# A change to a kernel

A Trainium2 kernel in Tile. Each change is traced through the code before it is run; then its result is given, and at the end why.

## The inputs

The reference program's inputs, by name, type and shape:

~~~text
x: float32 [32, 512, 128]
adj: float32 [32, 512, 512]
L0_gnn_W: float32 [128, 128]
L0_gnn_b: float32 [128]
L1_gnn_W_in: float32 [128, 128]
L1_gnn_b_in: float32 [128]
L1_gnn_W_out: float32 [128, 128]
L1_gnn_b_out: float32 [128]
L1_gnn_W_node: float32 [128, 128]
L1_gnn_b_node: float32 [128]
L1_gnn_W_upd: float32 [128, 384]
L1_gnn_b_upd: float32 [128]
L2_gnn_ws0: float32 [128, 128]
L2_gnn_bs0: float32 [128]
L2_gnn_wd0: float32 [128, 128]
L2_gnn_bd0: float32 [128]
L2_gnn_wn0: float32 [128, 128]
L2_gnn_bn0: float32 [128]
L2_gnn_wu0: float32 [384, 128]
L2_gnn_bu0: float32 [128]
L2_gnn_ws1: float32 [128, 128]
L2_gnn_bs1: float32 [128]
L2_gnn_wd1: float32 [128, 128]
L2_gnn_bd1: float32 [128]
L2_gnn_wn1: float32 [128, 128]
L2_gnn_bn1: float32 [128]
L2_gnn_wu1: float32 [384, 128]
L2_gnn_bu1: float32 [128]
L2_gnn_ws2: float32 [256, 128]
L2_gnn_bs2: float32 [128]
L2_gnn_wd2: float32 [256, 128]
L2_gnn_bd2: float32 [128]
L2_gnn_wn2: float32 [256, 128]
L2_gnn_bn2: float32 [128]
L2_gnn_wu2: float32 [384, 128]
L2_gnn_bu2: float32 [128]
L2_gnn_ws3: float32 [384, 128]
L2_gnn_bs3: float32 [128]
L2_gnn_wd3: float32 [384, 128]
L2_gnn_bd3: float32 [128]
L2_gnn_wn3: float32 [384, 128]
L2_gnn_bn3: float32 [128]
L2_gnn_wu3: float32 [384, 128]
L2_gnn_bu3: float32 [128]
L3_gnn_W_msg: float32 [128, 128]
L3_gnn_b_msg: float32 [128]
L3_gnn_W_ih: float32 [384, 128]
L3_gnn_b_ih: float32 [384]
L3_gnn_W_hh: float32 [384, 128]
L3_gnn_b_hh: float32 [384]
~~~

## The kernel

This version passes the check below. Lines that stand in the diff are not repeated here, as marked.

~~~python
# ... lines 1 to 5 stand in the diff
import concourse.tile as tile
from concourse import mybir
from concourse._compat import with_exitstack
from concourse.bass_utils import run_bass_kernel_spmd
from concourse.masks import make_identity
F32 = mybir.dt.float32
AF = mybir.ActivationFunctionType
ALU = mybir.AluOpType
AX = mybir.AxisListType
P = 128
B, N, D = 32, 512, 128
NC = N // P
LN_EPS = 1e-5
# ... lines 19 to 25 stand in the diff
W_L1_UPD = W_L1_NODE + D
W_L2 = []
_at = W_L1_UPD + 3 * D
for _k in L2_CHUNKS:
    W_L2.append((_at, _at + _k * 2 * D))
    _at += _k * 3 * D
W_L3_MSG = _at
W_L3_IH = W_L3_MSG + D
W_L3_HH = W_L3_IH + 3 * D
W_COLS = W_L3_HH + 3 * D
RAW_L2 = []
_at = 0
for _k in L2_CHUNKS:
# ... lines 39 to 54 stand in the diff
    brow: bass.AP,
    out: bass.AP,
):
# ... lines 58 to 361 stand in the diff
        "brow": np.ascontiguousarray(np.concatenate(line)),
    }
    nc = bacc.Bacc("TRN2", target_bir_lowering=False, num_devices=1)
    args = [nc.dram_tensor(f"in_{k}", v.shape, F32, kind="ExternalInput").ap() for k, v in arrays.items()]
    args.append(nc.dram_tensor("out", (B, N, D), F32, kind="ExternalOutput").ap())
    with tile.TileContext(nc) as tc:
        gnn_stack(tc, *args)
    r = run_bass_kernel_spmd(nc, [{f"in_{k}": v for k, v in arrays.items()}], core_ids=[0])
    return r.results[0]["out"]
~~~

## The check

Each version is built for the chip and then run in the instruction-level simulator with its race detector on. The run must end, and the outputs must be finite and agree with the reference within bounds. A version can fail by a data race, a semaphore race, a deadlock, NaN or inf, wrong values, a read of memory that it has not written, or a refusal by the build. The simulator fills memory that was never written with NaN and refuses most reads of bytes that still belong to an earlier tile. Tile gives a tile its slot at its first write; tiles of one tag take their slots in the order in which the code first writes them, while other ready work may be reordered; a deadlock over slots is found when the kernel is built.

## Change 1, to the kernel above

~~~diff
--- before.py
+++ after.py
@@ -1,5 +1,5 @@
+import heapq
 from contextlib import ExitStack
-from itertools import chain
 import numpy as np
 import concourse.bacc as bacc
 import concourse.bass as bass
@@ -19,7 +19,7 @@
 NORM_EPS = 1e-12
 L2_CHUNKS = (1, 1, 2, 3)
 LANES = 2
-LAG = 18
+PERIOD = 72.0
 W_L0 = 0
 W_L1_IO = W_L0 + D
 W_L1_NODE = W_L1_IO + 2 * D
@@ -39,16 +39,137 @@
     RAW_L2.append((_at, _at + _k * 3 * D))
     _at += (_k + 1) * 3 * D
 RAW_COLS = _at
-C_L0, C_L1_NODE, C_L1_UPD, C_L2, C_L3_IH, C_L3_HH = 0, 1, 2, 3, 19, 22
-C_COLS = 25
-R_L1_IO, R_L3_MSG = 0, 2 * D
-R_COLS = 3 * D
+C_L1_NODE, C_L2 = 0, 1
+C_COLS = C_L2 + 4 * len(L2_CHUNKS)
+R_L0, R_L1_IO, R_L1_UPD, R_L3_MSG, R_L3_G, R_L3_HRZ = (k * D for k in (0, 1, 3, 4, 5, 9))
+R_COLS = 11 * D
+class Buf:
+    def __init__(self, plan, name, tag, shape, psum=False):
+        self.plan, self.name, self.tag, self.shape, self.psum = plan, name, tag, shape, psum
+        self.uses = []
+        self.left = 0
+        self.slot = self.old = None
+        self.tile = None
+    def ap(self):
+        if self.tile is None:
+            pool, slot = (self.plan.psum, self.slot) if self.psum else (self.plan.sb, self.slot)
+            tag = f"{'bank' if self.psum else self.tag}_{slot}"
+            self.tile = pool.tile(list(self.shape), F32, name=self.name, tag=tag, bufs=1)
+        return self.tile
+class Op:
+    __slots__ = ("engine", "us", "land", "emit", "after", "next", "waits", "bufs", "batch", "tail", "index", "ready", "key")
+class Plan:
+    BANKS = 8
+    SIGNAL = {"PE": 0.2, "DVE": 0.06, "ACT": 0.06, "POOL": 0.1, "SP": 0.0, "AQ": 0.0}
+    def __init__(self, sb, psum, slots, lane_slots):
+        self.sb, self.psum, self.slots, self.lane_slots = sb, psum, slots, lane_slots
+        self.ops, self.tags = [], {}
+        self.batch = 0
+    def buf(self, tag, shape=(P, N), name=None):
+        slots = self.slots.get(tag)
+        if slots is None:
+            tag, slots = f"{tag}_{self.batch % LANES}", self.lane_slots.get(tag, 1)
+        b = Buf(self, f"{name or tag}_{self.batch}", tag, shape)
+        made = self.tags.setdefault(tag, [])
+        b.slot, b.old = len(made) % slots, made[-slots] if len(made) >= slots else None
+        made.append(b)
+        return b
+    def bank(self, name):
+        return Buf(self, f"ps_{name}_{self.batch}", "bank", (P, N), psum=True)
+    def op(self, engine, us, emit, reads=(), writes=(), land=0.0):
+        o = Op()
+        o.engine, o.us, o.land, o.emit, o.batch = engine, us, land, emit, self.batch
+        o.after, o.next, o.bufs, o.index = {}, [], [], len(self.ops)
+        for group, written in ((reads, False), (writes, True)):
+            for item in group:
+                buf, part = item if isinstance(item, tuple) else (item, None)
+                if written and buf.old is not None:
+                    for other, _, _ in buf.old.uses:
+                        o.after[other] = True
+                for other, p, w in buf.uses:
+                    if (w or written) and other is not o and (part is None or p is None or part & p):
+                        o.after[other] = True
+                buf.uses.append((o, part, written))
+                if buf not in o.bufs:
+                    o.bufs.append(buf)
+        self.ops.append(o)
+        return o
+    def order(self):
+        for o in self.ops:
+            o.waits = len(o.after)
+            for other in o.after:
+                other.next.append(o)
+            for buf in o.bufs:
+                buf.left += 1
+        for o in reversed(self.ops):
+            own = o.us + o.land + self.SIGNAL[o.engine]
+            o.tail = own + max((n.tail for n in o.next if n.batch == o.batch), default=0.0)
+            o.key = (o.batch * PERIOD - o.tail, o.index)
+        engines = {e: [] for e in self.SIGNAL}
+        free = dict.fromkeys(engines, 0.0)
+        banks = list(range(self.BANKS))
+        events = []
+        seq = 0
+        def offer(o, at):
+            nonlocal seq
+            seq += 1
+            heapq.heappush(events, (at, seq, o, "ready"))
+        for o in self.ops:
+            o.ready = 0.0
+            if not o.waits:
+                offer(o, 0.0)
+        done = []
+        while events:
+            now = events[0][0]
+            while events and events[0][0] <= now + 1e-9:
+                _, _, o, what = heapq.heappop(events)
+                if what == "ready":
+                    heapq.heappush(engines[o.engine], (o.key, o))
+                elif what == "end":
+                    for buf in o.bufs:
+                        buf.left -= 1
+                        if buf.psum and not buf.left:
+                            banks.append(buf.slot)
+            for e, queue in engines.items():
+                if free[e] > now + 1e-9 or not queue:
+                    continue
+                held, o = [], None
+                while queue:
+                    item = heapq.heappop(queue)
+                    new = [x for x in item[1].bufs if x.psum and x.slot is None]
+                    if len(new) > len(banks):
+                        held.append(item)
+                        continue
+                    o = item[1]
+                    for x in new:
+                        x.slot = banks.pop(0)
+                    break
+                for item in held:
+                    heapq.heappush(queue, item)
+                if o is None:
+                    continue
+                done.append(o)
+                free[e] = now + o.us
+                seq += 1
+                heapq.heappush(events, (free[e], seq, o, "free"))
+                end = now + o.us + o.land
+                seq += 1
+                heapq.heappush(events, (end + self.SIGNAL[e], seq, o, "end"))
+                for n in o.next:
+                    n.waits -= 1
+                    same = n.engine == e and e not in ("SP", "AQ")
+                    n.ready = max(n.ready, now + o.us if same else end + self.SIGNAL[e])
+                    if not n.waits:
+                        offer(n, n.ready)
+        assert len(done) == len(self.ops), "the plan does not end"
+        return done
 @with_exitstack
 def gnn_stack(
     ctx: ExitStack,
     tc: tile.TileContext,
     x: bass.AP,
     adj: bass.AP,
+    adjt: bass.AP,
     w: bass.AP,
     raw: bass.AP,
     bcol: bass.AP,
@@ -58,304 +179,338 @@
     nc = tc.nc
     const = ctx.enter_context(tc.tile_pool(name="const", bufs=1))
     sb = ctx.enter_context(tc.tile_pool(name="sb", bufs=1))
-    psum = ctx.enter_context(tc.tile_pool(name="psum", bufs=8, space=bass.MemoryType.PSUM))
-    loaded = {}
-    def load(b):
-        lane = b % LANES
-        xt = sb.tile([P, NC, D], F32, name=f"x{b}", tag=f"x_{lane}", bufs=2)
-        nc.sync.dma_start(xt, x[b].rearrange("(c p) d -> p c d", p=P))
-        a = sb.tile([P, NC, N], F32, name=f"a{b}", tag=f"a_{lane}", bufs=2)
-        nc.sync.dma_start(a, adj[b].rearrange("(c p) n -> p c n", p=P))
-        loaded[b] = xt, a
-    load(0)
+    psum = ctx.enter_context(tc.tile_pool(name="psum", bufs=1, space=bass.MemoryType.PSUM))
+    dram = ctx.enter_context(tc.tile_pool(name="dram", bufs=1, space=bass.MemoryType.DRAM))
+    slots = {"x": 3, "a": 2, "aT": 3, "m1": 2, "m2": 2, "bounce": 2, "rows": 2, "sq": 1}
+    lane_slots = {"xr": 2, "h": 1, "t": 2, "agg": 2, "f": 4, "v8": 2, "sc": 2}
+    plan = Plan(sb, psum, slots, lane_slots)
+    plan.dram = dram
     w_sb = const.tile([P, W_COLS], F32, name="w_sb")
     c_sb = const.tile([P, C_COLS], F32, name="c_sb")
     r_sb = const.tile([P, R_COLS], F32, name="r_sb")
-    nc.scalar.dma_start(c_sb, bcol)
-    first, second = W_L2[0][0], W_L3_MSG
-    nc.scalar.dma_start(w_sb[:, :first], w[:, :first])
-    nc.scalar.dma_start(r_sb, bass.AP(tensor=brow.tensor, offset=brow.offset, ap=[[0, P], [1, R_COLS]]))
-    load(1)
-    raws = []
-    for i, tag in enumerate(("m1_1", "m1_1", "a_1", "aT_1")):
-        if i == 1:
-            raws.append(raws[0])
-            continue
-        lo, hi = RAW_L2[i][0], (RAW_L2 + [(RAW_COLS, 0)])[max(i + 1, 2)][0]
-        rt = sb.tile([P, NC, N], F32, name=f"raw{i}", tag=tag, bufs=2 if tag == "a_1" else 1)
-        rt = rt.rearrange("p c n -> p (c n)")
-        nc.scalar.dma_start(rt[:, :hi - lo], raw[:, lo:hi])
-        raws.append((rt, lo))
-    nc.scalar.dma_start(w_sb[:, second:], w[:, first:])
+    rf_sb = const.tile([P, len(L2_CHUNKS) * 2 * D], F32, name="rf_sb")
+    cf_sb = const.tile([P, len(L2_CHUNKS)], F32, name="cf_sb")
     ident = const.tile([P, P], F32, name="ident")
-    make_identity(nc, ident)
-    neg_half = const.tile([P, 3 * NC], F32, name="neg_half")
-    nc.gpsimd.memset(neg_half, -0.5)
-    half_rz = const.tile([P, 2], F32, name="half_rz")
-    nc.vector.tensor_add(half_rz, c_sb[:, C_L3_IH:C_L3_IH + 2], c_sb[:, C_L3_HH:C_L3_HH + 2])
-    nc.vector.tensor_scalar_mul(half_rz, half_rz, 0.5)
+    neg_half = const.tile([P, 2 * NC], F32, name="neg_half")
     def wt(col, n=D):
         return w_sb[:, col:col + n]
-    def bc(col):
-        return c_sb[:, col:col + 1]
-    rf_sb = const.tile([P, len(L2_CHUNKS) * 2 * D], F32, name="rf_sb")
-    cf_sb = const.tile([P, len(L2_CHUNKS)], F32, name="cf_sb")
-    def fold():
+    def along(buf_ap, col, n, reps):
+        return buf_ap[:, None, col:col + n].to_broadcast([P, reps, n])
+    def t_mm(n):
+        return n * 0.00167 + 0.008
+    def t_tt(n):
+        return (n + 140) / 960
+    def t_ts(n):
+        return (n / 2 + 140) / 960
+    def t_act(n, pointers=0):
+        return 0.095 + 0.093 * pointers + n / 1200
+    def op(*args, **kwargs):
+        return plan.op(*args, **kwargs)
+    def const_buf(name, ap):
+        b = Buf(plan, name, name, None)
+        b.tile = ap
+        return b
+    W1, W2F, W3, CS, RS, RF, CF, ID, NH = (const_buf(n, t) for n, t in (
+        ("w1", w_sb), ("w2", w_sb), ("w3", w_sb), ("c_sb", c_sb), ("r_sb", r_sb), ("rf_sb", rf_sb),
+        ("cf_sb", cf_sb), ("ident", ident), ("neg_half", neg_half)))
+    def mm(ps, out_of, lhs, rhs, n, start, stop, reads, part=None):
+        op("PE", t_mm(n), lambda: nc.tensor.matmul(out_of(ps.ap()), lhs(), rhs(), start=start, stop=stop),
+           reads, [(ps, part) if part is not None else ps])
+    def setup():
+        op("POOL", 1.0, lambda: make_identity(nc, ident), [], [ID])
+        op("POOL", 0.2, lambda: nc.gpsimd.memset(neg_half, -0.5), [], [NH])
+        first = W_L2[0][0]
+        op("AQ", 0.1, lambda: nc.scalar.dma_start(c_sb, bcol), [], [CS], land=2.5)
+        op("AQ", 0.1, lambda: nc.scalar.dma_start(w_sb[:, :first], w[:, :first]), [], [W1], land=5)
+        op("AQ", 0.1, lambda: nc.scalar.dma_start(
+            r_sb, bass.AP(tensor=brow.tensor, offset=brow.offset, ap=[[0, P], [1, R_COLS]])), [], [RS], land=8)
+        op("DVE", 0.4, lambda: nc.vector.tensor_add(r_sb[:, R_L3_G:R_L3_G + 2 * D], r_sb[:, R_L3_G:R_L3_G + 2 * D],
+                                                    r_sb[:, R_L3_HRZ:R_L3_HRZ + 2 * D]), [RS], [RS])
+        raws = []
+        for i, tag in ((0, "m1"), (2, "aT"), (3, "m2")):
+            lo, hi = RAW_L2[i][0], RAW_L2[i + 1][0] if i == 2 else RAW_COLS if i == 3 else RAW_L2[2][0]
+            buf = plan.buf(tag, (P, NC, N), name=f"raw{i}")
+            op("AQ", 0.1, lambda buf=buf, lo=lo, hi=hi: nc.scalar.dma_start(
+                buf.ap().rearrange("p c n -> p (c n)")[:, :hi - lo], raw[:, lo:hi]), [], [buf], land=10)
+            raws += [(buf, lo)] * (2 if i == 0 else 1)
+        op("AQ", 0.1, lambda: nc.scalar.dma_start(w_sb[:, W_L3_MSG:], w[:, first:]), [], [W3], land=8)
         def block(i, col):
-            rt, lo = raws[i]
-            return rt[:, col - lo:col - lo + D]
+            buf, lo = raws[i]
+            return buf.ap().rearrange("p c n -> p (c n)")[:, col - lo:col - lo + D]
         for i, (k, (proj, upd)) in enumerate(zip(L2_CHUNKS, RAW_L2, strict=True)):
             part = [0, 2] * k + [1] * k
+            buf = raws[i][0]
             for lo in range(0, 3 * k, NC):
                 n = min(NC, 3 * k - lo)
-                ps = psum.tile([P, N], F32, name=f"ps_fold{i}_{lo}", tag="ps")
+                ps = plan.bank(f"fold{i}_{lo}")
                 for j in range(n):
-                    nc.tensor.matmul(ps[:, j * D:(j + 1) * D], block(i, proj + (lo + j) * D),
-                                     block(i, upd + part[lo + j] * D), start=True, stop=True)
-                nc.vector.tensor_copy(w_sb[:, W_L2[i][0] + lo * D:W_L2[i][0] + (lo + n) * D], ps[:, :n * D])
-            ps = psum.tile([P, N], F32, name=f"ps_foldb{i}", tag="ps")
+                    mm(ps, lambda t, j=j: t[:, j * D:(j + 1) * D],
+                       lambda i=i, c=proj + (lo + j) * D: block(i, c),
+                       lambda i=i, c=upd + part[lo + j] * D: block(i, c), D, True, True, [buf])
+                at = W_L2[i][0] + lo * D
+                op("DVE", t_tt(n * D), lambda ps=ps, n=n, at=at: nc.vector.tensor_copy(
+                    w_sb[:, at:at + n * D], ps.ap()[:, :n * D]), [ps], [W2F])
+            ps = plan.bank(f"foldb{i}")
+            c0 = C_L2 + 4 * i
             for j in range(2):
-                nc.tensor.matmul(ps[:, j * D:(j + 1) * D], c_sb[:, C_L2 + 4 * i + j:C_L2 + 4 * i + j + 1].to_broadcast([P, P]),
-                                 block(i, upd + 2 * j * D), start=True, stop=True)
-            nc.tensor.matmul(ps[:, 2 * D:2 * D + 1], block(i, upd + D), c_sb[:, C_L2 + 4 * i + 2:C_L2 + 4 * i + 3],
-                             start=True, stop=True)
-            nc.vector.tensor_copy(rf_sb[:, i * 2 * D:(i + 1) * 2 * D], ps[:, :2 * D])
-            nc.vector.tensor_add(cf_sb[:, i:i + 1], ps[:, 2 * D:2 * D + 1], c_sb[:, C_L2 + 4 * i + 3:C_L2 + 4 * i + 4])
+                mm(ps, lambda t, j=j: t[:, j * D:(j + 1) * D],
+                   lambda c=c0 + j: c_sb[:, c:c + 1].to_broadcast([P, P]),
+                   lambda i=i, c=upd + 2 * j * D: block(i, c), D, True, True, [buf, CS])
+            if i < 3:
+                mm(ps, lambda t: t[:, 2 * D:2 * D + 1], lambda i=i, c=upd + D: block(i, c),
+                   lambda c=c0 + 2: c_sb[:, c:c + 1], 1, True, True, [buf, CS])
+                op("DVE", 0.2, lambda ps=ps, i=i, c=c0 + 3: nc.vector.tensor_add(
+                    cf_sb[:, i:i + 1], ps.ap()[:, 2 * D:2 * D + 1], c_sb[:, c:c + 1]), [ps, CS], [CF])
+            else:
+                mm(ps, lambda t: t[:, 2 * D:2 * D + 1], lambda i=i, c=upd + D: block(i, c),
+                   lambda c=c0 + 2: c_sb[:, c:c + 1], 1, True, True, [buf, CS])
+                op("DVE", 0.2, lambda ps=ps, i=i, c=c0 + 3: nc.vector.tensor_add(
+                    cf_sb[:, i:i + 1], ps.ap()[:, 2 * D:2 * D + 1], c_sb[:, c:c + 1]), [ps, CS], [CF])
+            op("DVE", t_tt(2 * D), lambda ps=ps, i=i: nc.vector.tensor_copy(
+                rf_sb[:, i * 2 * D:(i + 1) * 2 * D], ps.ap()[:, :2 * D]), [ps], [RF])
     def program(b):
-        lane = b % LANES
-        def t(name, shape=(P, N), bufs=1):
-            return sb.tile(list(shape), F32, name=f"{name}_{b}", tag=f"{name}_{lane}", bufs=bufs)
-        def bank(name):
-            return psum.tile([P, N], F32, name=f"ps_{name}_{b}", tag="ps")
-        def inv_sqrt(dst, src, n):
-            nc.gpsimd.tensor_tensor(dst, src, neg_half[:, :n], op=ALU.pow)
-        xt, a = loaded.pop(b)
-        if b + LANES < B:
-            load(b + LANES)
-        def normed(xin):
-            st = t("bn", (P, NC, nc.vector.BN_STATS_DIM), 2)
-            mv = t("mv", (P, NC, nc.vector.BN_AGGR_DIM), 2)
-            for c in range(NC):
-                nc.vector.bn_stats(st[:, c, :], xin[:, c, :])
-            for c in range(NC):
-                nc.vector.bn_aggr(mv[:, c, :], st[:, c, :])
-            rs = t("rs", (P, 2, NC), 2)
-            nc.vector.tensor_scalar_add(rs[:, 0, :], mv[:, :, 1], LN_EPS)
-            inv_sqrt(rs[:, 1, :], rs[:, 0, :], NC)
-            xh = t("xh", (P, NC, D))
-            for c in range(NC):
-                nc.vector.tensor_scalar(xh[:, c, :], xin[:, c, :], mv[:, c, 0:1], rs[:, 1, c:c + 1],
-                                        op0=ALU.subtract, op1=ALU.mult)
-            return xh
-        def transposed(src):
-            ps = bank("t")
-            for c in range(NC):
-                nc.tensor.transpose(ps[:, c * P:(c + 1) * P], src[:, c * P:(c + 1) * P], ident)
-            return ps
-        def hidden_t(xin, tag):
-            xh = normed(xin)
-            yield
-            ps = transposed(xh.rearrange("p c d -> p (c d)"))
-            hT = t(tag)
-            nc.scalar.activation(hT, ps, AF.Relu)
+        plan.batch = b
+        def buf(tag, shape=(P, N), name=None):
+            return plan.buf(tag, shape, name)
+        def flat(t):
+            return t.ap().rearrange("p c d -> p (c d)")
+        rows_shape = (P, NC, D)
+        xt, a, aT = buf("x", rows_shape), buf("a", (P, NC, N)), buf("aT", (P, NC, N))
+        op("SP", 0.1, lambda: nc.sync.dma_start(xt.ap(), x[b].rearrange("(c p) d -> p c d", p=P)), [], [xt], land=2.8)
+        op("SP", 0.1, lambda: nc.sync.dma_start(a.ap(), adj[b].rearrange("(c p) n -> p c n", p=P)), [], [a], land=5.3)
+        op("SP", 0.1, lambda: nc.sync.dma_start(aT.ap(), adjt[b].rearrange("(c p) n -> p c n", p=P)), [], [aT], land=5.3)
+        def moments(xin, v8):
+            st, mv = buf("bn", (P, NC, nc.vector.BN_STATS_DIM)), buf("mv", (P, NC, nc.vector.BN_AGGR_DIM))
+            for c in range(NC):
+                op("DVE", 0.22, lambda c=c: nc.vector.bn_stats(st.ap()[:, c, :], xin.ap()[:, c, :]), [xin], [(st, {c})])
+            for c in range(NC):
+                op("DVE", 0.09, lambda c=c: nc.vector.bn_aggr(mv.ap()[:, c, :], st.ap()[:, c, :]), [(st, {c})], [(mv, {c})])
+            op("DVE", 0.16, lambda: nc.vector.tensor_scalar_add(v8.ap()[:, 0:NC], mv.ap()[:, :, 1], LN_EPS), [mv], [(v8, {0})])
+            return mv
+        def normed(xin, out_tag, extra=None):
+            v8 = buf("v8", (P, 2 * NC))
+            n = NC
+            mv = moments(xin, v8)
+            if extra:
+                extra(v8)
+                n = 2 * NC
+            inv = buf("sc", (P, 3 * NC))
+            op("POOL", 0.35 + 0.17 * n, lambda: nc.gpsimd.tensor_tensor(inv.ap()[:, :n], v8.ap()[:, :n], neg_half[:, :n], op=ALU.pow),
+               [v8, NH], [(inv, {0})])
+            at = 0
+            if extra:
+                at = 2 * NC
+                op("DVE", 0.16, lambda: nc.vector.tensor_mul(inv.ap()[:, at:at + NC], inv.ap()[:, 0:NC], inv.ap()[:, NC:2 * NC]),
+                   [(inv, {0})], [(inv, {1})])
+            nb = buf("nb", (P, NC))
+            op("DVE", 0.16, lambda: nc.vector.scalar_tensor_tensor(nb.ap(), mv.ap()[:, :, 0], -1.0, inv.ap()[:, at:at + NC],
+                                                                   op0=ALU.mult, op1=ALU.mult), [mv, inv], [nb])
+            h = buf(out_tag, rows_shape)
+            for c in range(NC):
+                op("ACT", t_act(D, 2), lambda c=c: nc.scalar.activation(
+                    h.ap()[:, c, :], xin.ap()[:, c, :], AF.Relu, bias=nb.ap()[:, c:c + 1],
+                    scale=inv.ap()[:, at + c:at + c + 1]), [xin, nb, inv], [(h, {c})])
+            return h, inv
+        def transposed(h, tag, name=None):
+            ps = plan.bank("t")
+            for c in range(NC):
+                op("PE", 0.11, lambda c=c: nc.tensor.transpose(ps.ap()[:, c * P:(c + 1) * P], h.ap()[:, c, :], ident),
+                   [(h, {c}), ID], [(ps, {c})])
+            hT = buf(tag, name=name)
+            op("ACT", t_act(N), lambda: nc.scalar.copy(hT.ap(), ps.ap()), [ps], [hT])
             return hT
-        def residual(xin, yT, last=False):
-            ps = transposed(yT)
-            xo = t("x_out" if last else "x_res", (P, NC, D), 1 if last else 2)
-            nc.vector.tensor_add(xo.rearrange("p c d -> p (c d)"), xin.rearrange("p c d -> p (c d)"), ps)
-            return xo
-        def linear_t(ps, weights, rhs):
-            for k, (wk, rk) in enumerate(zip(weights, rhs, strict=True)):
-                nc.tensor.matmul(ps, wk, rk, start=(k == 0), stop=(k == len(rhs) - 1))
-        def aggregate(ps, feats, m, start=True, stop=True):
-            for c in range(NC):
-                nc.tensor.matmul(ps, feats[:, c, :], m[:, c, :], start=(start and c == 0),
-                                 stop=(stop and c == NC - 1))
-        def paired_rows(tag, nodes, wcols, bias):
-            sd = t(tag, (P, NC, 2 * D))
+        def aggregate(ps, feats, lo, m, start=True, stop=True):
+            for c in range(NC):
+                mm(ps, lambda t: t, lambda c=c: feats.ap()[:, c, lo:lo + D], lambda c=c: m.ap()[:, c, :], N,
+                   start and c == 0, stop and c == NC - 1, [(feats, {c}), m])
+        def linear_t(ps, cols, rhs, wbuf, start=True, stop=True):
+            for k, (col, r) in enumerate(zip(cols, rhs, strict=True)):
+                mm(ps, lambda t: t, lambda col=col: wt(col), lambda r=r: r.ap(), N, start and k == 0,
+                   stop and k == len(rhs) - 1, [r, wbuf])
+        def linear_rows(ps, cols, lhs, wbuf):
+            for c in range(NC):
+                for k, (col, m) in enumerate(zip(cols, lhs, strict=True)):
+                    mm(ps, lambda t, c=c: t[:, c * D:(c + 1) * D], lambda m=m, c=c: m.ap()[:, c * P:(c + 1) * P],
+                       lambda col=col: wt(col), D, k == 0, k == len(lhs) - 1, [m, wbuf])
+        def paired_rows(nodes, wcols, wbuf, bias, bbuf, col):
+            sd = buf("sd", (P, NC, 2 * D))
             for h in range(NC // 2):
-                ps = bank("sd")
+                ps = plan.bank("sd")
                 for j in range(2):
                     c = 2 * h + j
                     for k, nk in enumerate(nodes):
-                        nc.tensor.matmul(ps[:, j * 2 * D:(j + 1) * 2 * D], nk[:, c * P:(c + 1) * P],
-                                         wt(wcols + k * 2 * D, 2 * D), start=(k == 0),
-                                         stop=(k == len(nodes) - 1))
-                nc.vector.tensor_add(sd[:, 2 * h:2 * h + 2, :], ps.rearrange("p (j v) -> p j v", j=2),
-                                     bias[:, None, :].to_broadcast([P, 2, 2 * D]))
+                        mm(ps, lambda t, j=j: t[:, j * 2 * D:(j + 1) * 2 * D],
+                           lambda nk=nk, c=c: nk.ap()[:, c * P:(c + 1) * P],
+                           lambda k=k: wt(wcols + k * 2 * D, 2 * D), 2 * D, k == 0, k == len(nodes) - 1, [nk, wbuf])
+                op("DVE", t_tt(N), lambda ps=ps, h=h: nc.vector.tensor_add(
+                    sd.ap()[:, 2 * h:2 * h + 2, :], ps.ap().rearrange("p (j v) -> p j v", j=2),
+                    along(bias, col, 2 * D, 2)), [ps, bbuf], [(sd, {2 * h, 2 * h + 1})])
             return sd
-        def elu_tail(dst, z, m, e):
-            nc.scalar.activation(e, m, AF.Exp)
-            nc.vector.scalar_tensor_tensor(dst, e, -1.0, z, op0=ALU.add, op1=ALU.max)
-        stat = t("stat", (P, 3 * NC), 2)
-        nc.vector.tensor_reduce(stat[:, 0:NC], a, AX.X, ALU.add)
-        xh = normed(xt)
-        yield
-        aT = t("aT", (P, NC, N))
-        for j in range(NC):
-            ps = bank("aT")
-            for i in range(NC):
-                nc.tensor.transpose(ps[:, i * P:(i + 1) * P], a[:, i, j * P:(j + 1) * P], ident)
-            (nc.vector.tensor_copy if j % 2 else nc.scalar.copy)(aT[:, j, :], ps)
-        sq = t("z")
+        def tt(dst, fn, n, reads, engine="DVE"):
+            op(engine, t_tt(n), fn, reads, [dst])
+        def degree(v8):
+            stat = buf("stat", (P, NC))
+            op("DVE", 2.2, lambda: nc.vector.tensor_reduce(stat.ap(), a.ap(), AX.X, ALU.add), [a], [stat])
+            op("DVE", 0.16, lambda: nc.vector.tensor_scalar_add(v8.ap()[:, NC:], stat.ap(), 1.0), [stat], [(v8, {1})])
+        hr, inv0 = normed(xt, "h", degree)
+        ps = plan.bank("agg")
+        aggregate(ps, hr, 0, aT, stop=False)
         for c in range(NC):
-            nc.scalar.activation(sq, a[:, c, :], AF.Square, accum_out=stat[:, NC + c:NC + c + 1])
+            mm(ps, lambda t, c=c: t[:, c * P:(c + 1) * P], lambda c=c: hr.ap()[:, c, :], lambda: ident, P, False, c == NC - 1,
+               [(hr, {c}), ID])
+        agg = buf("agg")
+        op("ACT", t_act(N), lambda: nc.scalar.copy(agg.ap(), ps.ap()), [ps], [agg])
+        ps0 = plan.bank("lin")
+        linear_rows(ps0, [W_L0], [agg], W1)
+        z, y = buf("t"), buf("t")
         for c in range(NC):
-            nc.scalar.activation(sq, aT[:, c, :], AF.Square, accum_out=stat[:, 2 * NC + c:2 * NC + c + 1])
-        clear = t("clear", (P, 3 * NC), 2)
-        nc.vector.tensor_scalar_add(clear[:, :NC], stat[:, :NC], 1.0)
-        nc.vector.tensor_scalar_max(clear[:, NC:], stat[:, NC:], NORM_EPS * NORM_EPS)
-        inv = t("inv", (P, 3 * NC), 2)
-        inv_sqrt(inv, clear, 3 * NC)
-        yield
-        rows = t("rows", (P, 3, N))
-        for s in range(3):
-            ps = bank("rows")
-            for c in range(NC):
-                k = s * NC + c
-                nc.tensor.transpose(ps[:, c * P:(c + 1) * P], inv[:, k:k + 1].to_broadcast([P, P]), ident)
-            nc.scalar.copy(rows[:, s, :], ps)
-        yield
-        hr = t("hr", (P, NC, D))
+            op("DVE", 0.28, lambda c=c: nc.vector.scalar_tensor_tensor(
+                z.ap()[:, c * D:(c + 1) * D], ps0.ap()[:, c * D:(c + 1) * D], inv0.ap()[:, NC + c:NC + c + 1],
+                r_sb[:, R_L0:R_L0 + D], op0=ALU.mult, op1=ALU.add), [ps0, inv0, RS], [(z, {c})])
+        tt(y, lambda: nc.vector.scalar_tensor_tensor(y.ap(), z.ap(), 0.01, z.ap(), op0=ALU.mult, op1=ALU.max), N, [z])
+        x1 = buf("xr", rows_shape)
+        tt(x1, lambda: nc.vector.tensor_add(flat(x1), flat(xt), y.ap()), N, [xt, y])
+        h1, _ = normed(x1, "h")
+        h1T = transposed(h1, "hT")
+        io = paired_rows([h1T], W_L1_IO, W1, r_sb, RS, R_L1_IO)
+        psn = plan.bank("node")
+        linear_t(psn, [W_L1_NODE], [h1T], W1)
+        zn, en, node = buf("t"), buf("t"), buf("node")
+        op("ACT", t_act(N, 1), lambda: nc.scalar.activation(en.ap(), psn.ap(), AF.Exp, bias=c_sb[:, C_L1_NODE:C_L1_NODE + 1]), [psn, CS], [en])
+        op("ACT", t_act(N, 1), lambda: nc.scalar.activation(zn.ap(), psn.ap(), AF.Identity, bias=c_sb[:, C_L1_NODE:C_L1_NODE + 1]), [psn, CS], [zn])
+        op("DVE", t_ts(N), lambda: nc.vector.tensor_scalar(en.ap(), en.ap(), 1.0, -1.0, op0=ALU.min, op1=ALU.add), [en], [en])
+        tt(node, lambda: nc.vector.tensor_max(node.ap(), zn.ap(), en.ap()), N, [zn, en])
+        rep = buf("big", (P, NC, 2 * D), name="rep")
+        for h in range(2):
+            s, part = slice(2 * h, 2 * h + 2), {2 * h, 2 * h + 1}
+            op("ACT", t_act(N), lambda s=s: nc.scalar.activation(rep.ap()[:, s, :], io.ap()[:, s, :], AF.Exp), [(io, part)], [(rep, part)])
+            op("DVE", t_ts(N), lambda s=s: nc.vector.tensor_scalar(rep.ap()[:, s, :], rep.ap()[:, s, :], 1.0, -1.0, op0=ALU.min, op1=ALU.add),
+               [(rep, part)], [(rep, part)])
+            op("DVE", t_tt(N), lambda s=s: nc.vector.tensor_max(rep.ap()[:, s, :], rep.ap()[:, s, :], io.ap()[:, s, :]),
+               [(rep, part), (io, part)], [(rep, part)])
+        psi = plan.bank("agg")
+        aggregate(psi, rep, 0, aT)
+        agg_in = buf("agg")
+        op("ACT", t_act(N), lambda: nc.scalar.copy(agg_in.ap(), psi.ap()), [psi], [agg_in])
+        pso = plan.bank("agg")
+        aggregate(pso, rep, D, a)
+        agg_out = buf("agg")
+        op("ACT", t_act(N), lambda: nc.scalar.copy(agg_out.ap(), pso.ap()), [pso], [agg_out])
+        psu = plan.bank("upd")
+        linear_rows(psu, [W_L1_UPD, W_L1_UPD + D, W_L1_UPD + 2 * D], [agg_in, node, agg_out], W1)
+        u1, y1 = buf("t"), buf("t")
+        tt(u1, lambda: nc.vector.tensor_add(u1.ap().rearrange("p (c v) -> p c v", c=NC), psu.ap().rearrange("p (c v) -> p c v", c=NC),
+                                            along(r_sb, R_L1_UPD, D, NC)), N, [psu, RS])
+        op("ACT", t_act(N), lambda: nc.scalar.activation(y1.ap(), u1.ap(), AF.Tanh), [u1], [y1])
+        x2 = buf("xr", rows_shape)
+        tt(x2, lambda: nc.vector.tensor_add(flat(x2), flat(x1), y1.ap()), N, [x1, y1])
+        stat = buf("stat2", (P, 2 * NC))
+        sq = buf("sq")
         for c in range(NC):
-            nc.vector.tensor_scalar(hr[:, c, :], xh[:, c, :], 0.0, inv[:, c:c + 1], op0=ALU.max, op1=ALU.mult)
-        ps = bank("agg")
-        aggregate(ps, hr, aT, stop=False)
+            for s, m in ((0, a), (1, aT)):
+                op("ACT", 0.72, lambda c=c, s=s, m=m: nc.scalar.activation(
+                    sq.ap(), m.ap()[:, c, :], AF.Square, accum_out=stat.ap()[:, s * NC + c:s * NC + c + 1]), [m], [sq, (stat, {s * NC + c})])
+        inv = buf("inv", (P, 2 * NC))
+        op("DVE", 0.16, lambda: nc.vector.tensor_scalar_max(stat.ap(), stat.ap(), NORM_EPS * NORM_EPS), [stat], [stat])
+        op("POOL", 1.7, lambda: nc.gpsimd.tensor_tensor(inv.ap(), stat.ap(), neg_half, op=ALU.pow), [stat, NH], [inv])
+        bounce, rows = buf("bounce", (2 * NC, P)), buf("rows", (P, 2, N))
+        def bounced():
+            bounce.tile = dram.tile([2 * NC, P], F32, name=f"bounce_{b}", tag=f"bounce_{bounce.slot}", bufs=1)
+            nc.sync.dma_start(bounce.tile.rearrange("k p -> p k"), inv.ap())
+        def spread():
+            d = bounce.tile
+            nc.sync.dma_start(rows.ap().rearrange("p s n -> p (s n)"),
+                              bass.AP(tensor=d.tensor, offset=d.offset, ap=[[0, P], [1, 2 * N]]))
+        op("SP", 0.1, bounced, [inv], [bounce], land=4)
+        op("SP", 0.1, spread, [bounce], [rows], land=4)
+        m1, m2 = buf("m1", (P, NC, N)), buf("m2", (P, NC, N))
+        for s, (m, of) in enumerate(((m1, aT), (m2, a))):
+            for c in range(NC):
+                op("DVE", t_tt(N), lambda m=m, of=of, c=c, s=s: nc.vector.tensor_mul(m.ap()[:, c, :], of.ap()[:, c, :], rows.ap()[:, s, :]),
+                   [of, rows], [(m, {c})])
+        h2, _ = normed(x2, "h")
+        f0 = transposed(h2, "f", "f0")
+        f, stashed = [f0], [f0]
+        for i, (wsd, wn) in enumerate(W_L2):
+            sd = paired_rows(f, wsd, W2F, rf_sb, RF, i * 2 * D)
+            ps = plan.bank("agg")
+            linear_t(ps, [wn + k * D for k in range(len(f))], f, W2F, stop=False)
+            for m, lo in ((m1, 0), (m2, D)):
+                for c in range(NC):
+                    mm(ps, lambda t: t, lambda c=c, lo=lo, sd=sd: sd.ap()[:, c, lo:lo + D], lambda c=c, m=m: m.ap()[:, c, :], N,
+                       False, lo > 0 and c == NC - 1, [(sd, {c}), (m, {c})])
+            f_new = buf("f", name=f"f{i + 1}")
+            op("ACT", t_act(N, 1), lambda ps=ps, i=i, f_new=f_new: nc.scalar.activation(f_new.ap(), ps.ap(), AF.Tanh, bias=cf_sb[:, i:i + 1]),
+               [ps, CF], [f_new])
+            stashed.append(f_new)
+            f = {0: [f_new], 1: [f_new, stashed[1]], 2: [f_new, stashed[1], stashed[0]], 3: [f_new]}[i]
+        pst = plan.bank("t")
         for c in range(NC):
-            nc.tensor.matmul(ps[:, c * P:(c + 1) * P], hr[:, c, :], ident, start=False, stop=(c == NC - 1))
-        agg = t("agg_a", bufs=2)
-        nc.vector.tensor_mul(agg, ps, rows[:, 0, :])
-        yield
-        ps = bank("lin")
-        linear_t(ps, [wt(W_L0)], [agg])
-        z = t("z")
-        nc.scalar.activation(z, ps, AF.Identity, bias=bc(C_L0))
-        yT = t("yT", bufs=2)
-        nc.vector.scalar_tensor_tensor(yT, z, 0.01, z, op0=ALU.mult, op1=ALU.max)
-        yield
-        xr = residual(xt, yT)
-        yield
-        hT = yield from hidden_t(xr, "hT")
-        yield
-        io = paired_rows("sd", [hT], W_L1_IO, r_sb[:, R_L1_IO:R_L1_IO + 2 * D])
-        ps = bank("node")
-        linear_t(ps, [wt(W_L1_NODE)], [hT])
-        zn, mn, en, node = t("zn"), t("mn"), t("en"), t("self")
-        nc.scalar.activation(zn, ps, AF.Identity, bias=bc(C_L1_NODE))
-        nc.vector.tensor_scalar_min(mn, zn, 0.0)
-        elu_tail(node, zn, mn, en)
-        rep = t("rep", (P, NC, 2 * D))
-        nc.vector.tensor_scalar_min(rep, io, 0.0)
-        elu_tail(rep, io, rep, rep)
-        yield
-        ps = bank("agg")
-        aggregate(ps, rep[:, :, :D], aT)
-        agg_in = t("agg_a", bufs=2)
-        nc.scalar.copy(agg_in, ps)
-        ps = bank("agg")
-        aggregate(ps, rep[:, :, D:], a)
-        agg_out = t("agg_b")
-        nc.vector.tensor_copy(agg_out, ps)
-        yield
-        ps = bank("upd")
-        linear_t(ps, [wt(W_L1_UPD + k * D) for k in range(3)], [agg_in, node, agg_out])
-        yT = t("yT", bufs=2)
-        nc.scalar.activation(yT, ps, AF.Tanh, bias=bc(C_L1_UPD))
-        yield
-        xr = residual(xr, yT)
-        yield
-        if b == 0:
-            fold()
-        m1 = t("m1", (P, NC, N))
-        for m, raw_m, s in ((m1, aT, 1), (a, a, 2)):
-            for c in range(NC):
-                nc.vector.tensor_mul(m[:, c, :], raw_m[:, c, :], rows[:, s, :])
-        nodes = yield from hidden_t(xr, "f0")
-        yield
-        stashed = [nodes]
-        f = [nodes]
-        for i, (wsd, wn) in enumerate(W_L2):
-            sd = paired_rows("sd", f, wsd, rf_sb[:, i * 2 * D:(i + 1) * 2 * D])
-            ps = bank("agg")
-            for k, fk in enumerate(f):
-                nc.tensor.matmul(ps, wt(wn + k * D), fk, start=(k == 0), stop=False)
-            yield
-            aggregate(ps, sd[:, :, :D], m1, start=False, stop=False)
-            aggregate(ps, sd[:, :, D:], a, start=False)
-            y = t("yT", bufs=2) if i == 3 else t(f"f{i + 1}")
-            nc.scalar.activation(y, ps, AF.Tanh, bias=cf_sb[:, i:i + 1])
-            yield
-            stashed.append(y)
-            f = {0: [y], 1: [y, stashed[1]], 2: [y, stashed[1], stashed[0]], 3: [y]}[i]
-        xr = residual(xr, f[0])
-        yield
-        hT = yield from hidden_t(xr, "hT")
-        yield
-        ps = bank("msg")
+            op("PE", 0.11, lambda c=c: nc.tensor.transpose(pst.ap()[:, c * P:(c + 1) * P], f[0].ap()[:, c * P:(c + 1) * P], ident),
+               [f[0], ID], [(pst, {c})])
+        x3 = buf("xr", rows_shape)
+        tt(x3, lambda: nc.vector.tensor_add(flat(x3), flat(x2), pst.ap()), N, [x2, pst])
+        h3, _ = normed(x3, "h")
+        h3T = transposed(h3, "hT")
+        psm = plan.bank("msg")
+        linear_rows(psm, [W_L3_MSG], [h3T], W3)
+        msg = buf("agg", rows_shape, name="msg")
+        tt(msg, lambda: nc.vector.tensor_add(msg.ap(), psm.ap().rearrange("p (c v) -> p c v", c=NC), along(r_sb, R_L3_MSG, D, NC)),
+           N, [psm, RS])
+        psa = plan.bank("agg")
+        aggregate(psa, msg, 0, aT)
+        mT = buf("agg", name="mT")
+        op("ACT", t_act(N), lambda: nc.scalar.activation(mT.ap(), psa.ap(), AF.Tanh), [psa], [mT])
+        g = buf("big", (P, NC, 4 * D), name="g")
         for c in range(NC):
-            nc.tensor.matmul(ps[:, c * P:(c + 1) * P], hT[:, c * P:(c + 1) * P], wt(W_L3_MSG),
-                             start=True, stop=True)
-        msg = t("hr", (P, NC, D))
-        nc.vector.tensor_add(msg, ps.rearrange("p (c v) -> p c v", c=NC),
-                             r_sb[:, None, R_L3_MSG:R_L3_MSG + D].to_broadcast([P, NC, D]))
-        ps_hn = bank("hn")
-        linear_t(ps_hn, [wt(W_L3_HH + 2 * D)], [hT])
-        hn = t("zn")
-        nc.scalar.activation(hn, ps_hn, AF.Identity, bias=bc(C_L3_HH + 2))
-        yield
-        ps = bank("agg")
-        aggregate(ps, msg, aT)
-        mT = t("agg_a", bufs=2)
-        nc.scalar.activation(mT, ps, AF.Tanh)
-        yield
-        gates = []
-        for g in range(2):
-            ps = bank("gate")
-            linear_t(ps, [wt(W_L3_HH + g * D), wt(W_L3_IH + g * D)], [hT, mT])
-            tg = t(("mn", "en")[g])
-            nc.scalar.activation(tg, ps, AF.Tanh, bias=half_rz[:, g:g + 1], scale=0.5)
-            gates.append(tg)
-        ps = bank("in")
-        linear_t(ps, [wt(W_L3_IH + 2 * D)], [mT])
-        u = t("z")
-        nc.vector.scalar_tensor_tensor(u, gates[0], 1.0, hn, op0=ALU.add, op1=ALU.mult)
-        nc.vector.scalar_tensor_tensor(u, u, 0.5, ps, op0=ALU.mult, op1=ALU.add)
-        n = t("self")
-        nc.scalar.activation(n, u, AF.Tanh, bias=bc(C_L3_IH + 2))
-        dl = t("agg_b")
-        nc.vector.tensor_sub(dl, hT, n)
-        nc.vector.scalar_tensor_tensor(dl, gates[1], 1.0, dl, op0=ALU.add, op1=ALU.mult)
-        yT = t("yT", bufs=2)
-        nc.vector.scalar_tensor_tensor(yT, dl, 0.5, n, op0=ALU.mult, op1=ALU.add)
-        yield
-        xo = residual(xr, yT, last=True)
-        nc.sync.dma_start(out[b].rearrange("(c p) d -> p c d", p=P), xo)
-    lanes = [chain.from_iterable(program(b) for b in range(lane, B, LANES)) for lane in range(LANES)]
-    for _ in range(LAG):
-        next(lanes[0])
-    while lanes:
-        lanes = [r for r in lanes if next(r, "ended") != "ended"]
+            ps = plan.bank("gate")
+            blk = slice(c * P, (c + 1) * P)
+            for m, lo, n, col, start, stop in ((h3T, 3, 1, W_L3_HH + 2 * D, True, True), (h3T, 0, 2, W_L3_HH, True, False),
+                                               (mT, 0, 2, W_L3_IH, False, True), (mT, 2, 1, W_L3_IH + 2 * D, True, True)):
+                mm(ps, lambda t, lo=lo, n=n: t[:, lo * D:(lo + n) * D], lambda m=m, blk=blk: m.ap()[:, blk],
+                   lambda col=col, n=n: wt(col, n * D), n * D, start, stop, [m, W3])
+            op("DVE", t_tt(N), lambda ps=ps, c=c: nc.vector.tensor_add(g.ap()[:, c, :], ps.ap(), r_sb[:, R_L3_G:R_L3_G + 4 * D]),
+               [ps, RS], [(g, {c})])
+        for h in range(2):
+            s, part = slice(2 * h, 2 * h + 2), {2 * h, 2 * h + 1}
+            op("ACT", t_act(N), lambda s=s: nc.scalar.activation(g.ap()[:, s, :2 * D], g.ap()[:, s, :2 * D], AF.Tanh, scale=0.5),
+               [(g, part)], [(g, part)])
+        u, n = buf("t", rows_shape), buf("t", rows_shape)
+        tt(u, lambda: nc.vector.scalar_tensor_tensor(u.ap(), g.ap()[:, :, 0:D], 1.0, g.ap()[:, :, 3 * D:], op0=ALU.add, op1=ALU.mult), N, [g])
+        tt(u, lambda: nc.vector.scalar_tensor_tensor(u.ap(), u.ap(), 0.5, g.ap()[:, :, 2 * D:3 * D], op0=ALU.mult, op1=ALU.add), N, [u, g])
+        op("ACT", t_act(N), lambda: nc.scalar.activation(n.ap(), u.ap(), AF.Tanh), [u], [n])
+        dl, xo = buf("node", rows_shape, name="dl"), buf("xr", rows_shape, name="xo")
+        tt(dl, lambda: nc.vector.tensor_sub(dl.ap(), h3.ap(), n.ap()), N, [h3, n])
+        tt(dl, lambda: nc.vector.scalar_tensor_tensor(dl.ap(), g.ap()[:, :, D:2 * D], 1.0, dl.ap(), op0=ALU.add, op1=ALU.mult), N, [g, dl])
+        tt(dl, lambda: nc.vector.scalar_tensor_tensor(dl.ap(), dl.ap(), 0.5, n.ap(), op0=ALU.mult, op1=ALU.add), N, [dl, n])
+        tt(xo, lambda: nc.vector.tensor_add(xo.ap(), x3.ap(), dl.ap()), N, [x3, dl])
+        op("SP", 0.1, lambda: nc.sync.dma_start(out[b].rearrange("(c p) d -> p c d", p=P), xo.ap()), [xo], [], land=2.3)
+    setup()
+    for b in range(B):
+        program(b)
+    for o in plan.order():
+        o.emit()
 def kernel(**inputs):
     g = {k: np.asarray(v) for k, v in inputs.items()}
     def rows(m):
         return [m[k:k + P] for k in range(0, m.shape[0], P)]
     w = [g["L0_gnn_W"], g["L1_gnn_W_in"].T, g["L1_gnn_W_out"].T, g["L1_gnn_W_node"].T]
     w += rows(g["L1_gnn_W_upd"].T)
+    w += [g["L3_gnn_W_msg"].T, g["L3_gnn_W_ih"].T, g["L3_gnn_W_hh"].T]
     raw = []
     for i in range(4):
         for s, d in zip(rows(g[f"L2_gnn_ws{i}"]), rows(g[f"L2_gnn_wd{i}"])):
             raw += [s.T, d.T]
         raw += [n.T for n in rows(g[f"L2_gnn_wn{i}"])] + rows(g[f"L2_gnn_wu{i}"])
-    w += [g["L3_gnn_W_msg"].T, g["L3_gnn_W_ih"].T, g["L3_gnn_W_hh"].T]
-    cols = [g["L0_gnn_b"], g["L1_gnn_b_node"], g["L1_gnn_b_upd"]]
-    line = [g["L1_gnn_b_in"], g["L1_gnn_b_out"]]
+    cols = [g["L1_gnn_b_node"]]
     for i in range(4):
         cols += [g[f"L2_gnn_b{k}{i}"] for k in "sdnu"]
-    cols += list(g["L3_gnn_b_ih"].reshape(3, D)) + list(g["L3_gnn_b_hh"].reshape(3, D))
-    line += [g["L3_gnn_b_msg"]]
+    ih, hh = g["L3_gnn_b_ih"], g["L3_gnn_b_hh"]
+    line = [g["L0_gnn_b"], g["L1_gnn_b_in"], g["L1_gnn_b_out"], g["L1_gnn_b_upd"], g["L3_gnn_b_msg"], ih, hh[2 * D:], hh[:2 * D]]
     arrays = {
         "x": np.ascontiguousarray(g["x"]),
         "adj": np.ascontiguousarray(g["adj"]),
+        "adjt": np.ascontiguousarray(g["adj"].transpose(0, 2, 1)),
         "w": np.ascontiguousarray(np.concatenate(w, axis=1)),
         "raw": np.ascontiguousarray(np.concatenate(raw, axis=1)),
         "bcol": np.ascontiguousarray(np.stack(cols, axis=1)),
~~~

### Trace

1. Hunks in order.
- Imports: `heapq` in, `chain` out.
- `LAG` becomes `PERIOD = 72.0`, used only in `o.key`.
- Constants: `C_COLS` = 17, `R_*` offsets 0, 1, 3, 4, 5, 9 times D, `R_COLS` = 11·D. New classes `Buf`, `Op`, `Plan`, which record ops, give SBUF slots round-robin and PSUM banks `bank_0..7`, and emit in a simulated order. New argument `adjt`.
- Body: PSUM pool `bufs=1`, new DRAM pool, `setup()` with the fold, `program(b)` rewritten; new tags `big`, `v8`, `sc`, `nb`, `stat2`, `bounce`, `rows`, `m2`; `inv` goes through DRAM.
- Host: `cols` cut to 17, `line` grown to 11·D, `adjt` added.

2. Host layout. `line`: L0 at 0, in/out at D, upd at 3D, msg at 4D, `ih` at 5D..8D, `hh[2D:]` at 8D, `hh[:2D]` at 9D..11D. This matches the `R_*` constants. The setup add folds 9D..11D into 5D..7D, so `R_L3_G` spans r, z, ih_n, hh_n, matching gate columns 0..3. `cols` = 1 + 16 = 17.

3. One tag, two shapes. `rep` is `big` (P,4,256) and `g` is `big` (P,4,512); same-tag tiles are sized to the largest, 8 KiB. `agg`, `t`, `node` hold (P,512) or (P,4,128), 2 KiB both.

4. SBUF sum per partition. Constants: `W_COLS` = 896 + 7·384 + 128 + 768 = 4480 floats = 17.5 KiB; `r_sb` 5.5; `rf_sb` 4; `ident` 0.5; total 27.5 KiB plus three small tiles. Shared: x 6, a 16, aT 24, m1 16, m2 16, rows 8, sq 2 = 88 KiB. Per lane: xr 4, h 2, t 4, agg 4, f 8, hT 2, node 2, sd 4, big 8 = 38 KiB, two lanes 76 KiB. Running total 191.5 KiB. Small tiles: per lane v8×2, sc×2, bn, mv, nb, stat, stat2, inv = 10, so 20 plus 3 constants, each at most 96 bytes of data. Padded by tens of bytes they add under 3 KiB, about 194 KiB against roughly 208 KiB usable. The passing code also carries many small tags with `bufs=2`. It fits.

5. Slot reuse against lifetime, since a live buffer evicted by its own reader makes a cycle.
- `xr` has 2 slots: x1 slot 0, x2 slot 1, x3 slot 0 (reads x2, old is x1, dead), xo slot 1 (reads x3, old is x2, dead).
- `f` has 4 slots and five buffers a batch: f4 takes f0's slot. At i = 3, `f` = [f3, f1, f0]; f0's readers are matmuls that precede f4's activation. No cycle.
- `agg` has 2 slots: agg, agg_in, agg_out (old agg), msg (old agg_in), mT (old agg_out). Reader pairs sit in different slots.
- `t`: z/y, zn/en, u1/y1, u/n each take both slots.
- `sd`, 1 slot: `io` is dead after `rep`. `big`: `rep` is dead before `g`. `node`: dead before `dl`.
- `h`, 1 slot: h3 is read by `dl`; the next h belongs to batch b+2.
- `sc`: `inv0` is read by z before the second later `normed`.
- Raw tiles: raw0 in m1 slot 0, batch 1's m1 has it as old; raw2 in aT slot 0, old of batch 2; raw3 in m2 slot 0. All `old.uses` are recorded earlier in program order, so every edge points backwards.

6. Can `order()` stall on banks and fail its assertion? An op needing a new bank is held while others proceed. A stall needs all 8 holders waiting on bankless ops. Among the holders that wait on another bank: the L2 `agg` bank, opened by `linear_t` and waiting on two `sd` banks; gate banks, whose `h3T` matmuls can start before `mT`, up to 4 a batch, while `psm` and `psa` still need a bank each. `psm` has the larger tail and is ready at the same time as the gate matmuls, so it goes first. Lane slots admit about two batches, one period apart. Worst case 4 + 4 needs both at L3 together; 4 gates plus the other lane's agg leave 3 banks. At start the fold banks each drain on one DVE copy. A stall is unlikely but not excluded by a line.

7. Emission order with tags of one slot. Emission is topological, and a bank is reassigned only after every use has ended, so all uses of the old tile are emitted before the new `pool.tile`. `Buf.ap()` creates each tile at its first write. That order can be run serially, so no slot cycle follows.

8. Late-bound lambdas. `mm` captures `ps` as a parameter. The copy `nc.scalar.copy(agg.ap(), ps.ap())` has no `ps=ps` default and lives in `program`'s scope. `ps` is rebound there: `ps = plan.bank("agg")` in the L2 loop and `ps = plan.bank("gate")` for c = 0..3. Emission happens after all `program(b)` calls, so this lambda sees the gate bank of c = 3, not the L0 aggregate. The op's `reads` still names the original bank.

9. Follow it. At the first emission, batch 0's copy, the gate Buf has `slot` set by `order()` and `tile` None. `ap()` calls `pool.tile(..., tag="bank_<slot>")` there and the copy reads it with no write before. The tile's writers are the gate matmuls, traced later, which depend on agg through the whole chain.
- Tile assigns a slot at the first write. The reader is traced first, so the history gives write-after-read only.
- The read has no earlier writer. Either the simulator meets bytes never written or belonging to another tile, or the build cannot place the tile.
- The tile object is created early in tag `bank_k`, but first writes follow code order, so other tiles of the tag are written before it. If the read waits for a slot that comes at the write, which waits on the read, the build finds a cycle. The Trainium skill does not say which the builder does.
- The true L0 bank is written by eight matmuls and never read.
Correct output is impossible on any schedule.

10. Other late bindings. `stat` inside `degree` is local. `inv` in `normed` is local, and `program`'s `inv` is bound once. `f` in the final transposes is bound last to `[f4]`, as intended. `n` and `u` are bound after the gate loop, whose lambdas use defaults. In `normed`, `n` and `at` are final before emission. These close.

11. Gate accumulation. Order on the bank: block 3 start/stop; blocks 0-1 start; mT onto 0-1 accumulate; block 2 start. The Trainium skill, page "PSUM — Partial Sum Buffer", states that a first matmul clears the written-bits of the whole bank. `part` is None, so write-after-write edges keep this order, and the last start comes after the accumulation. Sound. `linear_rows` closes each column group before the next.

12. Bounce DMA. `rearrange("k p -> p k")` gives 1024 single-element runs; a builder objection to the strided last dim cannot be judged from the printed lines. It would be a refusal at trace time, possible only.

13. Weighing. The fault of steps 8-9 is certain, and lies at the first aggregate of batch 0. Its plain form is a read of a PSUM tile that nothing has written. A build-time deadlock or refusal over that tile, or over the bounce DMA, ranks below as possible. The forecast is an unwritten read.

Verdict before the run: it reads memory that it has not written, or goes out of bounds (chance of passing: 1 in 100).

### Result

The version read memory that it had not written, or went out of bounds.

~~~text
RuntimeError: Attempt to read data for psum tensor ps_gate_0_190 (id: 5) accessed memory that's potentially conflicting with
  - ps_fold1_0_0_148 (line 57, id: 2)
~~~

## Trying a fix

Steps 8 and 9 found this fault. `ps_gate_0_190` is the `gate` bank of batch 0 that the late-bound `ps` names; `ps_fold1_0_0_148` is the setup tile whose bytes still occupy the bank. The lambda must keep its own bank; the other printed lambdas already do.

~~~diff
--- before.py
+++ after.py
@@ -360,5 +360,5 @@
                [(hr, {c}), ID])
         agg = buf("agg")
-        op("ACT", t_act(N), lambda: nc.scalar.copy(agg.ap(), ps.ap()), [ps], [agg])
+        op("ACT", t_act(N), lambda ps=ps: nc.scalar.copy(agg.ap(), ps.ap()), [ps], [agg])
         ps0 = plan.bank("lin")
         linear_rows(ps0, [W_L0], [agg], W1)
~~~

The default fixes `ps` to the bank that the eight aggregate matmuls write, which is also the bank that `reads` names, so plan and emitted code agree. No tile or byte is added. What the first fault may have hidden is the bounce through DRAM, whose second access is a hand-built `bass.AP` and could race if untracked, or a wrong value later in the rewritten layers. The layouts recount correctly, so a pass is likely. Chance of passing: 82 in 100.

The patched version passed the check.

The pass confirms the late binding as the fault and shows no second one in the simulator; the version was not run on a chip. The default cures it: the copy reads the tile that its matmuls write. The edit gives up no part of the change and adds no edge to the plan, since `reads` already named that bank. The forecast's doubt about the bounce through DRAM did not come true in this check.

## Why change 1 failed

A Python lambda looks up a free name when it is called, while a default argument is evaluated when the lambda is made. `o.emit()` runs after every `program(b)` has returned, so a free name is safe only where its value at that time is still the one meant. A default, a parameter that is not rebound and a name bound once all meet this. So do `at` in `normed` and the final `f`, which are rebound, but only before the lambdas that use them are made. This is Python's rule, visible in the code. The original kernel also rebinds `ps`, but it issues each instruction at once. A chip would be harmed too (not run): `agg` would take stale PSUM contents and the layer-0 aggregate would be lost.

The trace in hindsight. Steps 8 and 9 decided it, with the real cause. Step 6, "fold banks each drain on one DVE copy", is false: each of the four `foldb` banks has two DVE readers, `tensor_add` and `tensor_copy`. Step 7, "creates each tile at its first write", is false for the c = 3 gate tile, which is created at a read; step 9 corrected it. Step 1 lists `rows` among the new tags, which is false: the original already has `t("rows", (P, 3, N))`. The 191.5 KiB of step 4 recounts, but its padding and the 96 bytes rested on a guess. The result settles step 9's doubt: the kernel built, and the read met another tile's bytes. The patched version keeps the plan and the bounce DMA, so the doubts of steps 6 and 12 close for this check.

To carry over. When a change turns direct instruction calls into lambdas that are emitted later, list each lambda's free names and check whether any of them is rebound between the making of the lambda and its emission. The eagerly built `reads` list can be right while the emitted operand is another tile.
